# A change to a kernel

A Trainium2 kernel in raw Bass. Each change is traced through the code before it is run; then its result is given, and at the end why.

## The inputs

From the reference program:

~~~python
kernel_name = 'mk_metaformer_d2_conv_nchw128_r4_ab1854'
~~~

The reference program's inputs, by name, type and shape:

~~~text
x: float32 [2, 32, 64, 64]
L0_conv_e0b0c1: float32 [32, 32, 3, 3]
L0_conv_e0b0c2: float32 [32, 32, 3, 3]
L0_conv_e0b1c1: float32 [32, 32, 3, 3]
L0_conv_e0b1c2: float32 [32, 32, 3, 3]
L0_conv_e1b0c1: float32 [32, 32, 3, 3]
L0_conv_e1b0c2: float32 [32, 32, 3, 3]
L0_conv_e1b0ds: float32 [32, 32, 1, 1]
L0_conv_e1b1c1: float32 [32, 32, 3, 3]
L0_conv_e1b1c2: float32 [32, 32, 3, 3]
L0_conv_e2b0c1: float32 [32, 32, 3, 3]
L0_conv_e2b0c2: float32 [32, 32, 3, 3]
L0_conv_e2b0ds: float32 [32, 32, 1, 1]
L0_conv_e2b1c1: float32 [32, 32, 3, 3]
L0_conv_e2b1c2: float32 [32, 32, 3, 3]
L0_conv_dec0w: float32 [32, 32, 2, 2]
L0_conv_dec1w: float32 [32, 32, 2, 2]
L0_ffn_gate_w: float32 [16, 32]
L0_ffn_gate_b: float32 [16]
L0_ffn_weight1: float32 [16, 33, 128]
L0_ffn_weight2: float32 [16, 129, 32]
L1_conv_Wv: float32 [32, 32]
L1_conv_bv: float32 [32]
L1_conv_Wom: float32 [32, 108]
L1_conv_bom: float32 [108]
L1_conv_Wo: float32 [32, 32]
L1_conv_gamma: float32 [32]
L1_conv_beta: float32 [32]
L1_conv_Wc: float32 [32, 32]
L1_ffn_gate_w: float32 [16, 32]
L1_ffn_gate_b: float32 [16]
L1_ffn_weight1: float32 [16, 33, 128]
L1_ffn_weight2: float32 [16, 129, 32]
~~~

## The kernel

This version passes the check below. Parts that the changes do not touch are left out, as marked.

~~~python
import itertools
from contextlib import ExitStack
import numpy as np
import concourse.bass as bass
from concourse import mybir
F32 = mybir.dt.float32
I32 = mybir.dt.int32
ALU = mybir.AluOpType
ACT = mybir.ActivationFunctionType
AX_X = mybir.AxisListType.X
NI, C, HW = 2, 32, 64
R = 4
NY = HW // R
COLS = NI * NY * HW
BANK = 512
# ... lines 16 to 20 left out
G, K, CG = 4, 9, 8
SHIFT0 = -65
NSHIFT = 130
SPAN = 8
# ... lines 25 to 30 stand in the diff
VROWS = HW + SPAN - 1
VN = VROWS * CG
PY = TOP_SHIFT + VROWS
PX = TOP_SHIFT + 6 + 1 + HW
# ... lines 35 to 41 stand in the diff
S1 = ["e0b0c1", "e0b0c2", "e0b1c1", "e0b1c2", "e1b0c2", "e1b1c1", "e1b1c2", "e2b0c2", "e2b1c1", "e2b1c2"]
S2 = ["e1b0c1", "e2b0c1"]
DS = ["e1b0ds", "e2b0ds"]
# ... lines 45 to 47 left out
def columns(*sizes):
    at, out = 0, {}
    for name, n in sizes:
        out[name] = (at, at + n)
        at += n
    return out, at
# ... lines 54 to 60 stand in the diff
def constants():
    t = np.zeros((128, NCONST), np.float32)
    def put(name, a):
        lo, hi = CONST[name]
        t[:a.shape[0], lo:hi] = a
# ... lines 66 to 82 left out
    put("half", np.tile(np.eye(2).reshape(1, 4), (128, 1)))
    put("eps6", np.full((128, 1), 1e-6))
    put("eps5", np.full((128, 1), 1e-5))
    put("stack", p[:, None] % 64 == np.arange(64)[None])
    put("ones", np.ones((128, 128)))
    steps = SHIFT0 + np.arange(NSTEPS)
# ... lines 89 to 112 stand in the diff
        def sb(name, shape, dt=F32):
            return ctx.enter_context(nc.sbuf_tensor(name, shape, dt))
        def sem(name):
            return ctx.enter_context(nc.semaphore(name))
        planes = nc.dram_tensor("planes", [NI * G * PLANE], F32, kind="Internal").ap()
        X = sb("X", [128, COLS])
        cst = sb("cst", [128, NCST])
        Wo_bd = sb("Wo_bd", [128, 128])
        Wc_bd = sb("Wc_bd", [128, 128])
# ... lines 122 to 136 stand in the diff
            lo, hi = CONST[name]
            return cst[0:parts, lo:hi]
        ident = const("ident")
# ... lines 140 to 180 left out
        HY = SPAN * SLOTS * HW
        hy = area(8960, 2 * HY)
        ax = area(19200, 4 * SLOTS * HW).rearrange("p (b j t) -> p b j t", b=2, j=2)
        SHT = U
# ... lines 185 to 206 stand in the diff
        psA = ctx.enter_context(nc.psum_tensor("psA", [128, COLS], F32))
        psW = ctx.enter_context(nc.psum_tensor("psW", [128, 2, BANK], F32))
        T0 = ctx.enter_context(nc.psum_tensor("T0", [128, BANK], F32))
        T1 = ctx.enter_context(nc.psum_tensor("T1", [128, BANK], F32))
        x_in, ln_cst_in, cst_in, raw_in, small_in = [sem("x_in0"), sem("x_in1")], sem("ln_cst_in"), sem("cst_in"), sem("raw_in"), sem("small_in")
        ffn_in = sem("ffn_in")
# ... lines 213 to 228 left out
        f_pt, f_pts, f_pool, f_own, f_sum, f_rep = (sem("f_pt"), sem("f_pts"), sem("f_pool"), sem("f_own"),
                                                    sem("f_sum"), sem("f_rep"))
        f_spread, f_bd, f_h, f_hb, f_ht = sem("f_spread"), sem("f_bd"), sem("f_h"), sem("f_hb"), sem("f_ht")
        f_gelu, f_o, f_ob, f_ot, f_obs, f_y = (sem("f_gelu"), sem("f_o"), sem("f_ob"), sem("f_ot"), sem("f_obs"),
                                               sem("f_y"))
        f_one = sem("f_one")
# ... lines 235 to 241 stand in the diff
        v_loaded = [sem("v_loaded0"), sem("v_loaded1")]
        p_ready, w_sum, w_zeroed, m_ready, acc_sum, pe_turn = (sem("p_ready"), sem("w_sum"), sem("w_zeroed"),
                                                               sem("m_ready"), sem("acc_sum"), sem("pe_turn"))
        act_turn, dve_turn, sp_turn = sem("act_turn"), sem("dve_turn"), sem("sp_turn")
        d_smp, d_turn, d_val, d_wo, d_st, d_agg, d_mean, d_dev, d_varm = (
            sem("d_smp"), sem("d_turn"), sem("d_val"), sem("d_wo"), sem("d_st"), sem("d_agg"), sem("d_mean"), sem("d_dev"),
# ... lines 248 to 256 left out
        def windows(t, n, y0, ny, step=1, dx=0, w=None):
# ... lines 258 to 261 left out
        CONVS = [("e0b0c1", A[0], A[1], None, None, 64), ("e0b0c2", A[1], A[2], A[0], None, 64),
# ... lines 263 to 267 left out
        CHUNKS, FIRST_CHUNK = [], []
# ... lines 269 to 274 left out
        def psum_view(j):
            i, n, y0, ny = CHUNKS[j]
# ... lines 277 to 286 left out
        block = ctx.enter_context(nc.Block())
# ... lines 288 to 294 stand in the diff
            return psA[:, 1024 * b:1024 * b + 1024].rearrange("p (n s y) -> p n s y", n=NI, s=SPAN)
        def acc_bank(g):
            return ln_bank(g)[:, 0:BANK]
        def offsets(axis, g):
            return OM[:, (axis * G + g) * K:(axis * G + g + 1) * K, :].rearrange("p k y -> p (k y)")
        def hold(eng, value, lo, hi, reg=None, at_least=None, at_most=None):
            reg = reg or eng.alloc_register(f"held{next(held)}")
            if at_most is None and at_least is None:
                eng.reg_mov(reg, value)
                return eng.snap(reg, min_val=lo, max_val=hi)
            raw_value = scratch_of(eng)
            eng.reg_mov(raw_value, value)
            if at_most is not None:
                eng.reg_alu(reg if at_least is None else raw_value, eng.snap(raw_value), at_most, op=ALU.min)
            if at_least is not None:
                eng.reg_alu(reg, eng.snap(raw_value), at_least, op=ALU.max)
            return eng.snap(reg, min_val=lo, max_val=hi)
# ... lines 312 to 317 left out
        def registers(eng, *names):
            regs = {}
            for name in names:
                regs[name] = eng.alloc_register(name)
                eng.reg_mov(regs[name], 0)
            return regs
# ... lines 324 to 330 left out
        def spans(eng, ylo, yhi):
            tall = hold(eng, yhi - ylo + SPAN, SPAN, NSHIFT + SPAN, at_least=SPAN)
            return hold(eng, tall >> 3, 1, MAX_SPANS, at_most=MAX_SPANS)
# ... lines 334 to 352 stand in the diff
                return g, own[0], hold(eng, own[1] + ic * SPAN + SPAN, 0, TOP_SHIFT, reg=regs["next_y"], at_most=TOP_SHIFT), ic + 1
            return (hold(eng, more * -1 + (g + 1), g, g + 1, reg=regs["next_g"]),
                    hold(eng, more * (own[0] - after[0]) + after[0], 0, TOP_SHIFT, reg=regs["next_x"]),
                    hold(eng, more * (own[1] + ic * SPAN + SPAN - after[1]) + after[1], 0, TOP_SHIFT, reg=regs["next_y"],
                         at_most=TOP_SHIFT), None)
# ... lines 358 to 370 left out
        def dcn_sync(sp, l, regs):
# ... lines 372 to 385 left out
            def load_rows(b, g, x, y):
                for j in range(2):
                    src = bass.AP(planes.tensor, g * PLANE + x * PROW + y * CG + j * PROW,
# ... lines 389 to 403 stand in the diff
                m, nc_ = turns(sp, xlo, xhi), spans(sp, ylo, yhi)
                with sp.Fori(0, nc_) as ic:
                    y = hold(sp, ylo + ic * SPAN, 0, TOP_SHIFT, at_most=TOP_SHIFT)
# ... lines 407 to 411 left out
                    ng, nx, ny, _ = following(sp, regs, g, ic, nc_, (xlo, ylo), after)
# ... lines 413 to 418 stand in the diff
            for n in range(NI):
                for r in range(R):
                    src = bass.AP(x.tensor, n * C * HW * HW + r * HW, [[HW * HW, C], [R * HW, NY], [1, HW]])
                    sp.dma_start(X[32 * r:32 * r + 32, n * 1024:(n + 1) * 1024].rearrange(
                        "p (y x) -> p y x", x=HW), src).then_inc(x_in[n], 16)
            sp.dma_start(cst[:, FIRST_CONST:], consts[:, FIRST_CONST:NCST]).then_inc(cst_in, 16)
            sp.wait_ge(biases_zero, 1)
            for r in range(R):
                rows = slice(32 * r, 32 * r + 32)
                sp.dma_start(Wcat[rows], wcat).then_inc(small_in, 16)
                sp.dma_start(biases[32 * r:32 * r + 2], bias_rows.rearrange("h (t j) -> h t j", t=3)).then_inc(small_in, 16)
                sp.dma_start(wraw[rows, 0, :], wo).then_inc(small_in, 16)
                sp.dma_start(wraw[rows, 1, :], wct).then_inc(small_in, 16)
            sp.dma_start(tap_lut[:, :], tap_table).then_inc(small_in, 16)
# ... lines 433 to 439 stand in the diff
            for q in range(NQ):
                sp.wait_ge(x_upd, 3 * NQ + q + 1)
                n, half = divmod(q, 2)
# ... lines 443 to 449 left out
        def _(pool):
# ... lines 451 to 472 left out
            for ro in range(2):
                rows = slice(64 * ro, 64 * ro + 32)
# ... lines 475 to 525 left out
        def ln_bank(q):
            return [psW[:, 0], psW[:, 1], T0, T1][q]
# ... lines 528 to 552 left out
        def ln_dve(dve, i, src, ready, dst, after=None):
# ... lines 554 to 637 left out
        BOTTOM = ((slice(0, 32), 0), (slice(32, 64), 1), (slice(64, 96), 1), (slice(96, 128), 1))
# ... lines 639 to 884 left out
        def om_out(i, r):
            y0, ny = OM_GROUPS[i]
            rows = slice(R * y0 + r, R * (y0 + ny - 1) + r + 1, R)
# ... lines 888 to 890 left out
        def dcn_pe(pe, l, regs):
# ... lines 892 to 894 left out
            for i, (y0, ny) in enumerate(OM_GROUPS):
# ... lines 896 to 903 left out
                for r in range(R):
                    rows = slice(32 * r, 32 * r + 32)
                    pe.matmul(om_bank(i, r)[:, 0:140 * ny], const("ones")[rows],
                              biases[rows, 0:ny, :].rearrange("p t j -> p (t j)"), start=True, stop=False,
                              skip_group_check=True, tile_position=(32 * r, 0))
                for t in range(ny):
                    for r in range(R):
                        rows = slice(32 * r, 32 * r + 32)
# ... lines 912 to 923 left out
            clear(acc_bank(3))
            pe.wait_ge(d_spread, 2 * (l + 1))
# ... lines 926 to 989 stand in the diff
                if b % 4 == 3:
                    mm.then_inc(d_turn, 1)
            pe.wait_ge(d_val, NQ * (l + 1))
            for q in range(NQ):
                pe.matmul(bank(psA, q), Wo_bd[:, :], bank(VAL, q), start=True, stop=True).then_inc(d_wo, 1)
# ... lines 995 to 1008 left out
        def dcn_act(act, l, regs):
# ... lines 1010 to 1019 left out
            def hats(dst, src, at, done):
# ... lines 1021 to 1025 left out
                if done is not ax_ready:
                    act.sem_inc(act_turn, 1)
                act.activation(dst, dst, ACT.Relu, bias=1.0, scale=-1.0).then_inc(done, 1)
            def pair_hats(b, g, x):
                hats(ax[:, b, :, 0:TAPS], planes_of[:, bass.ds(g * TAPS, TAPS)], x, ax_ready)
            def row_hats(to, g, y, s0, n, done):
# ... lines 1032 to 1039 stand in the diff
                    .then_inc(w_zeroed, 1)
            group = [group_range(act, g) for g in range(G)]
            to = hold(act, (act.snap(regs["spans"]) & 1) * HY, 0, HY)
            pair_hats(0, 0, group[0][0])
# ... lines 1044 to 1050 stand in the diff
                m, nc_ = turns(act, xlo, xhi), spans(act, ylo, yhi)
                with act.Fori(0, nc_) as ic:
# ... lines 1053 to 1066 stand in the diff
            act.wait_ge(acc_sum, act.snap(regs["steps"]) + LEAD)
# ... lines 1068 to 1073 stand in the diff
                act.activation(dst, src, ACT.Copy).then_inc(d_val, 1)
            act.wait_ge(d_varm, l + 1)
            act.wait_ge(d_dev, 3 * l + 3)
            act.activation(small[:, 11:12], T1[:, 0:1], ACT.Sqrt, bias=const("eps5")).then_inc(d_std, 1)
# ... lines 1078 to 1085 left out
        def dcn_dve(dve, l, regs):
# ... lines 1087 to 1115 left out
            def step(ins):
                ins.then_inc(d_cmp, 1)
                own[0] += 1
            def settle():
                dve.wait_ge(d_cmp, OWN_STEPS * l + own[0])
# ... lines 1121 to 1129 left out
                step(dve.tensor_scalar(step_cmp[:, h], const("steps", 72)[:, NSTEPS * h:NSTEPS * (h + 1)],
                                       extreme[0:72, h:h + 1], None, ALU.is_le))
# ... lines 1132 to 1145 left out
                ins = dve.tensor_copy(ends_of[:, h], v[0:1].rearrange("p (a g) -> p a g", a=2))
            ins.then_inc(d_rng, 1)
# ... lines 1148 to 1183 stand in the diff
                h = hy[:, bass.ds(to + k * (HY // 4), HY // 4)].rearrange("p (s t) -> p s t", s=2)[:, :, 0:TAPS]
                dve.wait_ge(first_hats, 4 * l + k + 1)
                ins = dve.tensor_tensor(h, h, masks.rearrange("p (s t) -> p s t", s=1).broadcast_to([128, 2, TAPS]), ALU.mult)
            step(ins)
            settle()
# ... lines 1189 to 1251 stand in the diff
            dve.wait_ge(acc_sum, dve.snap(regs["steps"]) + LEAD)
# ... lines 1253 to 1258 stand in the diff
                dve.tensor_copy(dst, src).then_inc(d_val, 1)
            for q in range(NQ):
                dve.wait_ge(d_wo, NQ * l + q + 1)
                dve.bn_stats(stats[:, q, :], bank(psA, q)).then_inc(d_st, 1)
# ... lines 1263 to 1279 left out
            if l == 1:
                for q in range(NQ):
                    dve.wait_ge(d_bn, NQ + q + 1)
                    dve.tensor_tensor(rows_of(Zt, q), rows_of(Zt, q), block_rows(SHT, q), ALU.add).then_inc(d_zs, 1)
                for q in range(NQ):
                    dve.wait_ge(d_wc, q + 1)
                    dve.tensor_tensor(bank(X, q), bank(X, q), bank(psA, q), ALU.add).then_inc(x_upd, 1)
        LN_FOR = [(0, x_loaded, "eps6"), (1, x_updated(0), "eps5"), (2, x_updated(1), "eps6"),
                  (3, x_updated(2), "eps5")]
# ... lines 1289 to 1295 stand in the diff
            ln_pe(pe, 1, X, x_updated(0))
# ... lines 1297 to 1301 left out
            ffn_pe(pe, 1)
# ... lines 1303 to 1309 stand in the diff
            act.wait_ge(cst_in, 16)
# ... lines 1311 to 1317 left out
        @block.vector
# ... lines 1319 to 1326 stand in the diff
                dve.memset(bot[:, :, 0:nb, 0:w:w - 1], 0.0).then_inc(borders, 1)
# ... lines 1328 to 1340 left out
def prepare(inputs):
# ... lines 1342 to 1345 left out
    ds = np.stack([a("L0_conv_" + n)[:, :, 0, 0] for n in DS]).transpose(2, 0, 1).reshape(C, 64)
# ... lines 1347 to 1349 left out
    def planes(t):
        n = t.shape[0]
        off = t[:, :, 0:18].reshape(n, G, 3, 3, 2).transpose(0, 4, 1, 3, 2)
        mask = t[:, :, 18:27].reshape(n, 1, G, 3, 3).transpose(0, 1, 2, 4, 3)
        return np.concatenate([off, mask], axis=1).reshape(n, 108)
# ... lines 1355 to 1357 left out
    arrays = {
# ... lines 1359 to 1372 left out
        "bias_rows": np.stack([np.tile(bias, 3), np.tile(tap, 3)]),
# ... lines 1374 to 1386 left out
~~~

## The check

Each version is built for the chip and then run in the instruction-level simulator with its race detector on. The run must end, and the outputs must be finite and agree with the reference within bounds. A version can fail by a data race, a semaphore race, a deadlock, NaN or inf, wrong values, a read of memory that it has not written, or a refusal by the build. The simulator fills memory that was never written with NaN and refuses most reads of bytes that still belong to an earlier tile. The race detector takes semaphore waits and drains, with what follows from them, as order. Queue order serves between TensorE's matmuls and transposes, except in the row-tile case below; on another engine it does not order a compute instruction's write after an earlier compute instruction's read, whatever the distance. It also counts as data races, when nothing orders them, two engines on one PSUM bank and 32-partition quadrant, reads included; two matmuls from different row tiles of one tiling mode into one bank and quadrant; and two Pool instructions in which different Q7 cores both read or both write the same 16 partitions, the cores being counted from each operand's start partition. A wait on an engine's compute instruction covers its earlier compute instructions. Most reads of SBUF or PSUM bytes last written under another tensor's name are refused, padding included.

## Change 1, to the kernel above

~~~diff
--- before.py
+++ after.py
@@ -25,6 +25,7 @@
 MAX_SPANS = (NSHIFT + SPAN - 1) // SPAN
 MAX_PAIRS = NSHIFT // 2 + 1
 MIN_TURNS = 2
+NWORD = MAX_PAIRS * G * MAX_SPANS
 TOP_SHIFT = NSHIFT - 1
 SLOTS = K + 1
 TAPS = K * HW
@@ -35,7 +36,7 @@
 PROW = PY * CG
 PLANE = PX * PROW
 NSTEPS = NSHIFT - 1
-LEAD = 2
+LEAD = 4
 ZERO_REPEATS = 16
 ZERO = NI * G * PLANE // (128 * ZERO_REPEATS)
 BN_S = float(1.0 / np.sqrt(1.0 + 0.001))
@@ -54,7 +55,7 @@
 CONST, NCONST = columns(
     ("ident", 128), ("chan_mean", 128), ("chan_mean4", 4), ("eps6", 1), ("eps5", 1), ("row_mean", 128), ("same_expert", 128), ("to_expert", 32),
     ("from_expert", 128), ("quarter", 4), ("parity", 2), ("rowsel", 4), ("colsel", 4), ("half", 4),
-    ("stack", 64), ("ones", 128), ("steps", 2 * NSTEPS), ("shift", NSHIFT + 14), ("unit", 4), ("bit", K),
+    ("stack", 64), ("ones", 128), ("steps", 2 * NSTEPS), ("shift", NSHIFT + 14), ("unit", 2), ("span", MAX_SPANS), ("bit", K),
     ("own_quarter", 8), ("own_expert", 64))
 NCST = CONST["own_quarter"][0]
 FIRST_CONST = CONST["row_mean"][0]
@@ -89,24 +90,23 @@
     low = np.where(steps > SHIFT0, steps, FAR)
     put("steps", np.tile(np.concatenate([low, steps]), (128, 1)))
     put("shift", np.tile(-(SHIFT0 + np.arange(NSHIFT + 14)), (128, 1)))
-    put("unit", np.stack([2 * p + 1, 2 * p, SPAN * p + SPAN - 1, SPAN * p], axis=1))
-    put("bit", np.tile(2 ** np.arange(K), (128, 1)))
+    put("unit", np.stack([2 * p + 1, 2 * p], axis=1))
+    put("span", np.tile(SPAN * np.arange(MAX_SPANS), (128, 1)))
+    put("bit", np.tile(2 ** np.arange(K) + 2048, (128, 1)))
     return t
 def tap_lists():
-    t = np.zeros((1 << K, 2), np.int32)
+    t = np.zeros(1 << K, np.int64)
     for mask in range(1 << K):
         taps = [k for k in range(K) if mask >> k & 1]
         if len(taps) == K:
             taps = taps[1:]
-        word = 0
         for i in range(0, len(taps), 2):
             a, b = taps[i], taps[i + 1] if i + 1 < len(taps) else K
-            word |= (a | (K - b) << 4) << 4 * i
-        t[mask] = word, max((bin(mask).count("1") + 1) // 2, 1)
+            t[mask] |= (a | (K - b) << 4) << 4 * i
         if not taps:
-            t[mask, 0] = K
-    assert t.min() >= 0
-    return t.reshape(1, 2 << K)
+            t[mask] = K
+    assert 0 <= t.min() and t.max() < 1 << 31
+    return t.astype(np.int32).reshape(1, 1 << K)
 def metaformer_kernel(nc, x, convw, gate_w, gate_b, w1, w2, w2b, wcat, wo, gamma, beta,
                       wct, consts, tap_table, bias_rows, out):
     with ExitStack() as ctx:
@@ -122,15 +122,12 @@
         Wcat = sb("Wcat", [128, 140])
         biases = sb("biases", [128, 3, 140])
         wraw = sb("wraw", [128, 2, C])
-        tap_lut = sb("tap_lut", [1, 2 << K], I32)
+        tap_lut = sb("tap_lut", [1, 1 << K], I32)
         vecs = sb("vecs", [128, 2])
         stats = sb("stats", [128, 4, 6])
         small = sb("small", [128, 16])
         ranges = sb("ranges", [1, 4 * G], I32)
-        taps_x = sb("taps_x", [1, G, MAX_PAIRS], I32)
-        taps_y = sb("taps_y", [1, G, MAX_SPANS], I32)
-        rows_y = sb("rows_y", [1, G, MAX_PAIRS], I32)
-        arena = sb("arena", [128, 47240])
+        arena = sb("arena", [128, 47300])
         def area(at, n):
             return arena[:, at:at + n]
         def const(name, parts=128):
@@ -185,22 +182,27 @@
         T2 = area(25344, COLS)
         VAL = area(27392, COLS)
         Zt = area(29440, COLS)
-        Pt = area(34680, 4096).rearrange("p (b i t) -> p b i t", b=2, i=2)
-        Mt = area(38776, 2048).rearrange("p (i t) -> p i t", i=2)
+        Pt = area(34680, 2048).rearrange("p (i h t) -> p i h t", i=2, h=2)
+        Mt = area(36728, 2048).rearrange("p (i h t) -> p i h t", i=2, h=2)
         Vt = area(40824, 2 * NI * VN).rearrange("p (b n t) -> p b n t", b=2, n=NI)
         seen = area(43100, 144)
         tally = area(43244, 2)
+        words = area(26800, NWORD)[0:1, :].bitcast(I32)
+        unit_words = area(45000, G * MAX_SPANS).bitcast(I32)
+        reach = area(45068, 2 * G * MAX_SPANS * K).rearrange("p (h g i k) -> p h g i k", h=2, g=G, k=K)
+        unit_taps = area(46292, G * MAX_SPANS)
+        unit_rows = area(46360, 4 * G * MAX_SPANS).rearrange("p (h t) -> p h t", h=4)
         spread_in = area(43246, 144)[0:72, :].rearrange("p (h j) -> p h j", h=2)
         step_cmp = area(43390, 2 * NSTEPS)[0:72, :].rearrange("p (h s) -> p h s", h=2)
         extreme = area(43650, 2)
         box = area(43652, 144).rearrange("p (h a k) -> p h a k", h=2, k=K)
         base, top = area(43796, 8), area(43804, 8)
         rel = area(43812, 144).rearrange("p (h a k) -> p h a k", h=2, k=K)
-        in_reach = area(43956, 72).rearrange("p (a k) -> p a k", k=K)
-        tap_bits = area(44028, 72).rearrange("p (a k) -> p a k", k=K)
+        in_reach = area(43956, 36).rearrange("p (a k) -> p a k", k=K)
+        low_end = area(44064, 36).rearrange("p (a k) -> p a k", k=K)
+        tap_bits = area(44028, 36).rearrange("p (a k) -> p a k", k=K)
         row_ends = area(44100, 72).rearrange("p (h a k) -> p h a k", h=2, k=K)
         ends = area(44172, 8).rearrange("p (h g) -> p h g", h=2)
-        columns_of = area(44180, 12)
         first_mark = area(44193, 1)[0:1, :]
         zero_bank = area(44200, BANK)
         zeros = area(28112, ZERO)
@@ -235,7 +237,7 @@
         d_om, d_act, d_dve, d_vst = sem("d_om"), sem("d_om_act"), sem("d_om_dve"), sem("d_vst")
         d_seen, d_tr, d_spread, d_bc, d_rng, d_cmp = (sem("d_seen"), sem("d_tr"), sem("d_spread"), sem("d_bc"),
                                                       sem("d_rng"), sem("d_cmp"))
-        d_cols, d_flat, d_words = sem("d_cols"), sem("d_flat"), sem("d_words")
+        d_cols, d_words, words_read = sem("d_cols"), sem("d_words"), sem("words_read")
         pads_zero, z_bank = sem("pads_zero"), sem("z_bank")
         hat_abs, hat_y, hy_ready, ax_ready, first_hats, first_used = (
             sem("hat_abs"), sem("hat_y"), sem("hy_ready"), sem("ax_ready"), sem("first_hats"), sem("first_used"))
@@ -288,7 +290,7 @@
         OM_GROUPS = [(0, 3), (3, 3), (6, 3), (9, 3), (12, 3), (15, 1)]
         NOM = len(OM_GROUPS)
         OM_ACT = OM_DVE = 4 * NOM
-        OWN_STEPS = 20
+        OWN_STEPS = 36
         def om_bank(i, r):
             return ln_bank(r) if i % 2 == 0 else bank(psA, r)
         def w_bank(b):
@@ -334,19 +336,20 @@
         def load(eng, reg, table, at):
             eng.reg_load(reg, table[0:1, bass.ds(at, 1)])
             return eng.snap(reg, min_val=0, max_val=(1 << 31) - 1)
-        def tap_mask(eng, regs, g, ip, ic):
-            x = load(eng, regs["word_a"], taps_x[:, g, :], ip)
-            y = load(eng, regs["word_b"], taps_y[:, g, :], ic)
-            eng.reg_alu(regs["mask"], x, y, op=ALU.bitwise_and)
-            return eng.snap(regs["mask"], min_val=0, max_val=(1 << K) - 1)
-        def row_steps(eng, regs, g, ip, ic):
-            w = load(eng, regs["word_a"], rows_y[:, g, :], ip)
-            first = hold(eng, (w & 255) - ic * SPAN, 0, SPAN - 1, reg=regs["row"], at_least=0, at_most=SPAN - 1)
-            last = hold(eng, (w >> 8) - ic * SPAN, 1, SPAN, reg=regs["last"], at_most=SPAN, at_least=first + 1)
-            twice = hold(eng, last - first + 1, 2, SPAN + 1, reg=regs["last"], at_least=2)
-            count = hold(eng, twice >> 1, 1, SPAN // 2, reg=regs["rows"], at_least=1)
-            first = hold(eng, first, 0, SPAN - 2, reg=regs["row"], at_most=SPAN - count * 2, at_least=0)
-            return first, count
+        def unit_word(eng, regs, at, name="word"):
+            return load(eng, regs[name], words, at)
+        def row_pairs(eng, word, reg):
+            return hold(eng, word >> 16 & 15, 1, SPAN // 2, reg=reg, at_least=1, at_most=SPAN // 2)
+        def tap_pairs(eng, word, reg):
+            return hold(eng, word >> 12 & 15, 1, 5, reg=reg, at_least=1, at_most=5)
+        def next_spans(eng, regs, g, ic, nc):
+            here = ic + g * MAX_SPANS
+            if g == G - 1:
+                return hold(eng, here + 1, 0, G * MAX_SPANS - 1, reg=regs["after"], at_most=G * MAX_SPANS - 1)
+            more = hold(eng, ic + 1 < nc, 0, 1, reg=regs["more"])
+            return hold(eng, more * (here + 1 - (g + 1) * MAX_SPANS) + (g + 1) * MAX_SPANS, 0, G * MAX_SPANS - 1,
+                        reg=regs["after"], at_least=0, at_most=G * MAX_SPANS - 1)
+        UNIT = G * MAX_SPANS
         def following(eng, regs, g, ic, nc, own, after):
             more = hold(eng, ic + 1 < nc, 0, 1, reg=regs["more"]) if g < G - 1 else None
             if g == G - 1:
@@ -389,15 +392,17 @@
                                   [[PROW, HW], [G * PLANE, NI], [1, VN]])
                     sp.dma_start(Vt[64 * j:64 * j + 64, b], src).then_inc(v_loaded[b], 16)
             def weighed(g, ip, ic):
-                _, count = row_steps(sp, regs, g, ip, ic)
-                sp.reg_add(regs["steps"], regs["steps"], count * 2)
+                count = row_pairs(sp, unit_word(sp, regs, ip * UNIT + (ic + g * MAX_SPANS)), regs["rows"])
+                sp.reg_add(regs["steps"], regs["steps"], count * 4)
                 sp.reg_add(regs["units"], regs["units"], 1)
                 sp.wait_ge(m_ready, sp.snap(regs["steps"]))
             group = [group_range(sp, g) for g in range(G)]
             for b in range(2):
                 load_rows(b, 0, group[0][0] + 2 * b, group[0][2])
             sp.reg_add(regs["units"], regs["units"], 2)
-            sp.wait_ge(d_words, l + 1)
+            sp.wait_ge(d_cols, l + 1)
+            sp.dma_start(words.rearrange("p (i w) -> p i w", w=UNIT), unit_words[0:MAX_PAIRS, :]).then_inc(d_words, 16)
+            sp.wait_ge(d_words, 16 * (l + 1))
             for g in range(G):
                 xlo, xhi, ylo, yhi = group[g]
                 after = (group[g + 1][0], group[g + 1][2]) if g < G - 1 else None
@@ -413,6 +418,7 @@
                     for b in range(2):
                         weighed(g, m * 2 + (b - 2), ic)
                         load_rows(b, ng, nx + 2 * b, ny)
+            sp.sem_inc(words_read, 1)
         @block.sync
         def _(sp):
             sp.dma_start(cst[:, 0:FIRST_CONST], consts[:, 0:FIRST_CONST]).then_inc(ln_cst_in, 16)
@@ -433,7 +439,7 @@
             sp.dma_start(vecs[:, 0:1], bass.AP(gamma.tensor, 0, [[0, R], [1, C], [1, 1]])).then_inc(small_in, 16)
             sp.dma_start(vecs[:, 1:2], bass.AP(beta.tensor, 0, [[0, R], [1, C], [1, 1]])).then_inc(small_in, 16)
             load_ffn(sp, 0)
-            regs = registers(sp, "steps", "units", "word_a", "row", "last", "rows", "more", "next_g", "next_x", "next_y", "x")
+            regs = registers(sp, "steps", "units", "word", "rows", "more", "next_g", "next_x", "next_y", "x")
             for l in range(2):
                 dcn_sync(sp, l, regs)
             load_ffn(sp, 1)
@@ -926,64 +932,57 @@
             pe.matmul(ln_bank(1)[:, 0:144], const("ones", 72), spread_in.rearrange("p h j -> p (h j)"), start=True, stop=True,
                       skip_group_check=True).then_inc(d_bc, 1)
             clear(acc_bank(0))
-            pe.wait_ge(d_cols, l + 1)
-            for g in range(G):
-                for at, col, w in ((ln_bank(2)[0:1, MAX_PAIRS * g:MAX_PAIRS * (g + 1)], g, MAX_PAIRS),
-                                   (ln_bank(2)[0:1, 300 + MAX_SPANS * g:300 + MAX_SPANS * (g + 1)], 4 + g, MAX_SPANS),
-                                   (ln_bank(1)[0:1, 144 + MAX_PAIRS * g:144 + MAX_PAIRS * (g + 1)], 8 + g, MAX_PAIRS)):
-                    mm = pe.matmul(at, columns_of[:, col:col + 1], ident[:, 0:w], start=True, stop=True,
-                                   skip_group_check=True)
-            mm.then_inc(d_flat, 1)
-            pe.wait_ge(d_words, l + 1)
             clear(acc_bank(1))
             clear(acc_bank(2))
             if l == 0:
                 pe.sem_inc(w_sum, LEAD)
                 pe.sem_inc(acc_sum, LEAD)
                 pe.sem_inc(w_zeroed, 2)
-            def sums(g, ip, ic, b):
-                mask = tap_mask(pe, regs, g, ip, ic)
-                load(pe, regs["pairs"], tap_lut, mask * 2 + 1)
+            pe.wait_ge(d_words, 16 * (l + 1))
+            def sums(at, b):
+                word = unit_word(pe, regs, at)
+                row_pairs(pe, word, regs[f"rows{b}"])
+                pairs = tap_pairs(pe, word, regs["pairs"])
                 pe.wait_ge(w_zeroed, pe.snap(regs["units"]) + 1)
                 pe.sem_inc(pe_turn, 1)
                 pe.reg_add(regs["units"], regs["units"], 1)
-                with pe.Fori(0, pe.snap(regs["pairs"], min_val=1, max_val=5)):
-                    for i in range(2):
-                        pe.wait_ge(p_ready, pe.snap(regs["taps"]) + (i + 1))
+                with pe.Fori(0, pairs):
+                    for i, h in itertools.product(range(2), range(2)):
+                        pe.wait_ge(p_ready, pe.snap(regs["taps"]) + (2 * i + h + 1))
                         pe.sem_inc(pe_turn, 1)
                         for n in range(NI):
                             rows = slice(64 * n, 64 * n + 64)
                             for j in range(2):
-                                at = 1024 * b + BANK * n
-                                mm = pe.matmul(psA[64 * j:64 * j + 64, at:at + BANK], ident[rows, rows],
-                                               Pt[rows, b, i, BANK * j:BANK * (j + 1)], start=False, stop=True,
+                                at = 1024 * b + BANK * n + BANK // 2 * h
+                                mm = pe.matmul(psA[64 * j:64 * j + 64, at:at + BANK // 2], ident[rows, rows],
+                                               Pt[rows, i, h, BANK // 2 * j:BANK // 2 * (j + 1)], start=False, stop=True,
                                                skip_group_check=True, tile_position=(64 * n, 64 * j))
                         mm.then_inc(w_sum, 1)
-                    pe.reg_add(regs["taps"], regs["taps"], 2)
-            def accumulate(g, ip, ic):
-                _, count = row_steps(pe, regs, g, ip, ic)
-                with pe.Fori(0, count):
-                    for i in range(2):
-                        pe.wait_ge(m_ready, pe.snap(regs["steps"]) + (i + 1))
+                    pe.reg_add(regs["taps"], regs["taps"], 4)
+            def accumulate(g, b):
+                with pe.Fori(0, pe.snap(regs[f"rows{b}"], min_val=1, max_val=SPAN // 2)):
+                    for i, h in itertools.product(range(2), range(2)):
+                        pe.wait_ge(m_ready, pe.snap(regs["steps"]) + (2 * i + h + 1))
                         for n in range(NI):
-                            mm = pe.matmul(acc_bank(g)[64 * n:64 * n + 64], const("stack"),
-                                           Mt[:, i, BANK * n:BANK * (n + 1)], start=False, stop=True,
+                            mm = pe.matmul(acc_bank(g)[64 * n:64 * n + 64, BANK // 2 * h:BANK // 2 * (h + 1)], const("stack"),
+                                           Mt[:, i, h, BANK // 2 * n:BANK // 2 * (n + 1)], start=False, stop=True,
                                            skip_group_check=True, tile_position=(0, 64 * n))
                         mm.then_inc(acc_sum, 1)
-                    pe.reg_add(regs["steps"], regs["steps"], 2)
+                    pe.reg_add(regs["steps"], regs["steps"], 4)
             for g in range(G):
                 xlo, xhi, ylo, yhi = group_range(pe, g)
                 m, nc_ = turns(pe, xlo, xhi), spans(pe, ylo, yhi)
                 with pe.Fori(0, nc_) as ic:
-                    sums(g, 0, ic, 0)
+                    here = ic + g * MAX_SPANS
+                    sums(here, 0)
                     with pe.Fori(1, m) as i:
-                        sums(g, i * 2 - 1, ic, 1)
-                        accumulate(g, i * 2 - 2, ic)
-                        sums(g, i * 2, ic, 0)
-                        accumulate(g, i * 2 - 1, ic)
-                    sums(g, m * 2 - 1, ic, 1)
-                    accumulate(g, m * 2 - 2, ic)
-                    accumulate(g, m * 2 - 1, ic)
+                        sums((i * 2 - 1) * UNIT + here, 1)
+                        accumulate(g, 0)
+                        sums(i * 2 * UNIT + here, 0)
+                        accumulate(g, 1)
+                    sums((m * 2 - 1) * UNIT + here, 1)
+                    accumulate(g, 0)
+                    accumulate(g, 1)
             pe.wait_ge(d_smp, NQ * (l + 1))
             for b in range(NY):
                 mm = pe.transpose(psA[:, 128 * b:128 * b + 128], SMP[:, 128 * b:128 * b + 128], ident)
@@ -1032,8 +1031,8 @@
                 dst = hy[:, bass.ds(to + s0 * (SLOTS * HW), n * SLOTS * HW)].rearrange("p (s t) -> p s t", s=n)
                 hats(dst[:, :, 0:TAPS], planes_of[:, bass.ds(g * TAPS + G * TAPS, TAPS)], y + s0, done)
             def clear_weights(b, g, ip, ic):
-                _, count = row_steps(act, regs, g, ip, ic)
-                act.reg_add(regs["steps"], regs["steps"], count * 2)
+                count = row_pairs(act, unit_word(act, regs, ip * UNIT + (ic + g * MAX_SPANS)), regs["rows"])
+                act.reg_add(regs["steps"], regs["steps"], count * 4)
                 act.wait_ge(m_ready, act.snap(regs["steps"]))
                 act.activation(psA[:, 1024 * b:1024 * b + 1024].rearrange("p (n t) -> p n t", n=NI),
                                zero_bank.rearrange("p (n t) -> p n t", n=1).broadcast_to([128, NI, BANK]), ACT.Copy)\
@@ -1044,7 +1043,7 @@
             for k in range(4):
                 row_hats(to, 0, group[0][2], 2 * k, 2, first_hats)
             pair_hats(1, 0, group[0][0] + 2)
-            act.wait_ge(d_words, l + 1)
+            act.wait_ge(d_words, 16 * (l + 1))
             for g in range(G):
                 xlo, xhi, ylo, yhi = group[g]
                 after = (group[g + 1][0], group[g + 1][2]) if g < G - 1 else None
@@ -1053,14 +1052,14 @@
                     act.reg_add(regs["spans"], regs["spans"], 1)
                     to = hold(act, (act.snap(regs["spans"]) & 1) * HY, 0, HY)
                     ng, nx, ny, _ = following(act, regs, g, ic, nc_, (xlo, ylo), after)
-                    row_hats(to, ng, ny, 0, SPAN // 2, hat_y)
+                    for half in range(2):
+                        row_hats(to, ng, ny, SPAN // 2 * half, SPAN // 2, hat_y)
                     act.wait_ge(first_used, act.snap(regs["spans"]))
                     with act.Fori(1, m) as i:
                         for b in range(2):
                             x = hold(act, xlo + i * 4 + 2 * b, 0, TOP_SHIFT + 6, reg=regs["x"], at_most=TOP_SHIFT + 6)
                             pair_hats(b, g, x)
                             clear_weights(b, g, i * 2 + (b - 2), ic)
-                    row_hats(to, ng, ny, SPAN // 2, SPAN // 2, hat_y)
                     for b in range(2):
                         pair_hats(b, ng, nx + 2 * b)
                         clear_weights(b, g, m * 2 + (b - 2), ic)
@@ -1068,6 +1067,7 @@
             for g in range(1, G, 2):
                 dst, src = smp_out(g)
                 act.activation(dst, src, ACT.Copy).then_inc(d_smp, 1)
+            act.wait_ge(words_read, l + 1)
             for k in range(1, NQ, 2):
                 act.wait_ge(d_turn, NQ * l + k + 1)
                 dst, src = val_out(k)
@@ -1148,36 +1148,57 @@
             step(dve.tensor_tensor(rel, box, base.rearrange("p (h a k) -> p h a k", h=1, k=1).broadcast_to([128, 2, 8, K]),
                                    ALU.subtract))
             settle()
-            unit = const("unit")
-            for a in range(2):
-                step(dve.tensor_scalar(tap_bits[:, 4 * a:4 * a + 4], rel[:, 0, 4 * a:4 * a + 4], unit[:, 2 * a:2 * a + 1], None,
-                                       ALU.is_le))
-            settle()
-            for a in range(2):
-                step(dve.scalar_tensor_tensor(out=in_reach[:, 4 * a:4 * a + 4], in0=rel[:, 1, 4 * a:4 * a + 4],
-                                              scalar=unit[:, 2 * a + 1:2 * a + 2], in1=tap_bits[:, 4 * a:4 * a + 4],
-                                              op0=ALU.is_ge, op1=ALU.mult))
-            settle()
+            unit, span = const("unit"), const("span").rearrange("p (g i k) -> p g i k", g=1, k=1).broadcast_to(
+                [128, G, MAX_SPANS, K])
+            def along(t, *at):
+                return t[(slice(None),) + at].rearrange("p (g i) k -> p g i k", i=1).broadcast_to([128, G, MAX_SPANS, K])
+            step(dve.tensor_scalar(tap_bits, rel[:, 0, 0:G], unit[:, 0:1], None, ALU.is_le))
+            step(dve.tensor_scalar(low_end, rel[:, 0, G:2 * G], 1.0 - SPAN, None, ALU.add))
+            step(dve.tensor_tensor(reach[:, 1], along(rel, 1, slice(G, 2 * G)), span, ALU.is_ge))
+            settle()
+            step(dve.tensor_tensor(reach[:, 0], along(low_end), span, ALU.is_le))
+            step(dve.scalar_tensor_tensor(out=in_reach, in0=rel[:, 1, 0:G], scalar=unit[:, 1:2], in1=tap_bits,
+                                          op0=ALU.is_ge, op1=ALU.mult))
+            settle()
+            step(dve.tensor_tensor(reach[:, 0], reach[:, 0], reach[:, 1], ALU.mult))
             step(dve.tensor_tensor(tap_bits, in_reach, const("bit").rearrange("p (a k) -> p a k", a=1).broadcast_to(
-                [128, 8, K]), ALU.mult))
+                [128, G, K]), ALU.mult))
             for h, v in enumerate((-200.0, 1.0)):
-                step(dve.scalar_tensor_tensor(out=row_ends[:, h], in0=rel[:, h, 4:8], scalar=v, in1=in_reach[:, 0:4],
+                step(dve.scalar_tensor_tensor(out=row_ends[:, h], in0=rel[:, h, G:2 * G], scalar=v, in1=in_reach,
                                               op0=ALU.add, op1=ALU.mult))
             settle()
+            step(dve.tensor_tensor(reach[:, 1], reach[:, 0], along(tap_bits), ALU.mult))
             step(dve.tensor_reduce(ends[:, 0], row_ends[:, 0], AX_X, ALU.min))
             step(dve.tensor_reduce(ends[:, 1], row_ends[:, 1], AX_X, ALU.max))
-            dve.tensor_reduce(columns_of[:, 0:8], tap_bits, AX_X, ALU.add)
-            settle()
-            step(dve.tensor_scalar(ends[:, 0], ends[:, 0], 200.0, None, ALU.add))
-            settle()
-            dve.scalar_tensor_tensor(out=columns_of[:, 8:12], in0=ends[:, 1], scalar=256.0, in1=ends[:, 0], op0=ALU.mult,
+            settle()
+            step(dve.tensor_reduce(unit_taps, reach[:, 1], AX_X, ALU.add))
+            starts = const("span").rearrange("p (g i) -> p g i", g=1).broadcast_to([128, G, MAX_SPANS])
+            for h in range(2):
+                step(dve.tensor_tensor(unit_rows[:, h].rearrange("p (g i) -> p g i", g=G),
+                                       ends[:, h].rearrange("p (g i) -> p g i", i=1).broadcast_to([128, G, MAX_SPANS]),
+                                       starts, ALU.subtract))
+            settle()
+            first, last, height, count = [unit_rows[:, h] for h in range(4)]
+            step(dve.tensor_scalar(first, first, 200.0, 0.0, ALU.add, ALU.max))
+            step(dve.tensor_scalar(last, last, float(SPAN), 0.0, ALU.min, ALU.max))
+            step(dve.tensor_scalar(unit_taps, unit_taps, 2048.0, 4096.0, ALU.add, ALU.max))
+            settle()
+            step(dve.tensor_scalar(first, first, float(SPAN - 1), None, ALU.min))
+            settle()
+            step(dve.tensor_tensor(height, last, first, ALU.subtract))
+            settle()
+            step(dve.tensor_scalar(count, height, 3.0, 1.0, ALU.is_ge, ALU.add))
+            settle()
+            for v in (5.0, 7.0):
+                step(dve.scalar_tensor_tensor(out=count, in0=height, scalar=v, in1=count, op0=ALU.is_ge, op1=ALU.add))
+                settle()
+            step(dve.tensor_scalar(last, count, -2.0, float(SPAN), ALU.mult, ALU.add))
+            step(dve.scalar_tensor_tensor(out=unit_taps, in0=count, scalar=65536.0, in1=unit_taps, op0=ALU.mult, op1=ALU.add))
+            settle()
+            step(dve.tensor_tensor(first, first, last, ALU.min))
+            settle()
+            dve.scalar_tensor_tensor(out=unit_words, in0=first, scalar=1048576.0, in1=unit_taps, op0=ALU.mult,
                                      op1=ALU.add).then_inc(d_cols, 1)
-            dve.wait_ge(d_flat, l + 1)
-            dve.tensor_copy(taps_x[:, :, :], ln_bank(2)[0:1, 0:G * MAX_PAIRS].rearrange("p (g i) -> p g i", g=G))
-            dve.tensor_copy(taps_y[:, :, :], ln_bank(2)[0:1, 300:300 + G * MAX_SPANS].rearrange("p (g i) -> p g i", g=G))
-            dve.tensor_copy(rows_y[:, :, :], ln_bank(1)[0:1, 144:144 + G * MAX_PAIRS].rearrange("p (g i) -> p g i", g=G))\
-                .then_inc(d_words, 1)
-            dve.wait_ge(d_words, l + 1)
             masks = OM.rearrange("p j y -> p (j y)")[:, 2 * G * TAPS:2 * G * TAPS + TAPS]
             to = hold(dve, (dve.snap(regs["spans"]) & 1) * HY, 0, HY)
             for k in range(4):
@@ -1189,63 +1210,83 @@
             assert own[0] == OWN_STEPS, own[0]
             if l == 0:
                 dve.wait_ge(pads_zero, 2)
-            def weights(g, ip, ic, b, rows_at):
-                mask = tap_mask(dve, regs, g, ip, ic)
-                load(dve, regs["list"], tap_lut, mask * 2)
-                load(dve, regs["pairs"], tap_lut, mask * 2 + 1)
-                dve.reg_mov(regs["gate"], dve.snap(regs["ended"]) + LEAD)
+            def fetch(b, at):
+                word = unit_word(dve, regs, at, f"word{b}")
+                dve.reg_load(regs[f"list{b}"], tap_lut[0:1, bass.ds(word & 511, 1)])
+            def word_held(b):
+                return dve.snap(regs[f"word{b}"], min_val=0, max_val=(1 << 23) - 1)
+            def plan_rows(b):
+                row_pairs(dve, word_held(b), regs["rows"])
+                hold(dve, word_held(b) >> 20 & 7, 0, SPAN - 2, reg=regs["first"])
+            def weights(b, rows_at, next_at):
                 dve.reg_mov(regs["ended"], dve.snap(regs["taps"]))
                 dve.reg_add(regs["hats"], regs["hats"], 1)
                 dve.wait_ge(ax_ready, dve.snap(regs["hats"]))
                 dve.sem_inc(dve_turn, 1)
-                with dve.Fori(0, dve.snap(regs["pairs"], min_val=1, max_val=5)):
-                    w = dve.snap(regs["list"])
+                with dve.Fori(0, dve.snap(regs[f"pairs{b}"], min_val=1, max_val=5)):
+                    w = dve.snap(regs[f"list{b}"], min_val=0, max_val=(1 << 31) - 1)
                     slots = (hold(dve, (w & 15) * HW, 0, K * HW, reg=regs["slot0"]),
                              hold(dve, (w >> 4 & 15) * -HW + K * HW, 0, K * HW, reg=regs["slot1"]))
-                    for i in range(2):
-                        along_y = hy[:, bass.ds(rows_at, HY)].rearrange("p (j s t) -> p j s t", j=1, s=SPAN)[
-                            :, :, :, bass.ds(slots[i], HW)]
+                    for i, h in itertools.product(range(2), range(2)):
+                        along_y = hy[:, bass.ds(rows_at + h * (HY // 2), HY // 2)].rearrange(
+                            "p (j s t) -> p j s t", j=1, s=SPAN // 2)[:, :, :, bass.ds(slots[i], HW)]
                         along_x = ax[:, b].rearrange("p j (s t) -> p j s t", s=1)[:, :, :, bass.ds(slots[i], HW)]
-                        dve.wait_ge(w_sum, dve.snap(regs["gate"]) + i)
-                        dve.tensor_tensor(Pt[:, b, i].rearrange("p (j s y) -> p j s y", j=2, s=SPAN),
-                                          along_y.broadcast_to([128, 2, SPAN, HW]), along_x.broadcast_to([128, 2, SPAN, HW]),
-                                          ALU.mult).then_inc(p_ready, 1)
-                    dve.reg_mov(regs["list"], w >> 8)
-                    dve.reg_add(regs["taps"], regs["taps"], 2)
-                    dve.reg_mov(regs["gate"], dve.snap(regs["taps"]) + (LEAD - 1))
-            def weigh(g, ip, ic, b, summed):
-                first, count = row_steps(dve, regs, g, ip, ic)
+                        dve.wait_ge(w_sum, dve.snap(regs["taps"]) + (2 * i + h + 1))
+                        dve.tensor_tensor(Pt[:, i, h].rearrange("p (j s y) -> p j s y", j=2, s=SPAN // 2),
+                                          along_y.broadcast_to([128, 2, SPAN // 2, HW]),
+                                          along_x.broadcast_to([128, 2, SPAN // 2, HW]), ALU.mult).then_inc(p_ready, 1)
+                        if (i, h) == (0, 0):
+                            fetch(1 - b, next_at)
+                    dve.reg_mov(regs[f"list{b}"], w >> 8)
+                    dve.reg_add(regs["taps"], regs["taps"], 4)
+            def weigh(b, summed):
+                dve.reg_mov(regs["step"], dve.snap(regs["first"]))
+                dve.reg_mov(regs["bound"], dve.snap(regs["rows"]))
                 dve.wait_ge(w_sum, dve.snap(summed) + LEAD)
                 dve.wait_ge(v_loaded[b], dve.snap(regs["loads"]) * 16 + (32 - 16 * b))
                 dve.reg_add(regs["loads"], regs["loads"], 1)
-                with dve.Fori(0, count) as t:
-                    for i in range(2):
-                        s = hold(dve, first + t * 2 + i, 0, SPAN - 1, reg=regs["step"])
-                        w = psA[:, 1024 * b:1024 * b + 1024].rearrange("p (n t) -> p n t", n=NI)[:, :, bass.ds(s * HW, HW)]
-                        dve.wait_ge(acc_sum, dve.snap(regs["steps"]) + (LEAD - 1 + i))
-                        dve.tensor_tensor(Mt[:, i].rearrange("p (n y c) -> p n y c", n=NI, c=CG),
-                                          Vt[:, b, :, bass.ds(s * CG, HW * CG)].rearrange("p n (y c) -> p n y c", c=CG),
-                                          w.rearrange("p n (y c) -> p n y c", c=1).broadcast_to([128, NI, HW, CG]),
+                with dve.Fori(0, dve.snap(regs["bound"], min_val=1, max_val=SPAN // 2)):
+                    s = dve.snap(regs["step"], min_val=0, max_val=SPAN - 2)
+                    for i, h in itertools.product(range(2), range(2)):
+                        w = psA[:, 1024 * b:1024 * b + 1024].rearrange("p (n t) -> p n t", n=NI)[
+                            :, :, bass.ds((s + i) * HW + HW // 2 * h, HW // 2)]
+                        v = Vt[:, b, :, bass.ds((s + i) * CG + HW // 2 * CG * h, HW // 2 * CG)]
+                        dve.wait_ge(acc_sum, dve.snap(regs["steps"]) + (2 * i + h + 1))
+                        dve.tensor_tensor(Mt[:, i, h].rearrange("p (n y c) -> p n y c", n=NI, c=CG),
+                                          v.rearrange("p n (y c) -> p n y c", c=CG),
+                                          w.rearrange("p n (y c) -> p n y c", c=1).broadcast_to([128, NI, HW // 2, CG]),
                                           ALU.mult).then_inc(m_ready, 1)
-                    dve.reg_add(regs["steps"], regs["steps"], 2)
+                        if (i, h) == (0, 0):
+                            tap_pairs(dve, word_held(b), regs[f"pairs{b}"])
+                        if (i, h) == (0, 1):
+                            plan_rows(1 - b)
+                    dve.reg_add(regs["steps"], regs["steps"], 4)
+                    dve.reg_add(regs["step"], regs["step"], 2)
+            dve.wait_ge(d_words, 16 * (l + 1))
+            fetch(0, 0)
+            tap_pairs(dve, word_held(0), regs["pairs0"])
+            plan_rows(0)
             for g in range(G):
                 xlo, xhi, ylo, yhi = group_range(dve, g)
                 m, nc_ = turns(dve, xlo, xhi), spans(dve, ylo, yhi)
                 with dve.Fori(0, nc_) as ic:
+                    here = ic + g * MAX_SPANS
                     done = dve.snap(regs["spans"])
                     rows_at = hold(dve, (done & 1) * HY, 0, HY)
                     dve.wait_ge(hy_ready, done * 2 + 1)
                     dve.sem_inc(dve_turn, 1)
-                    weights(g, 0, ic, 0, rows_at)
+                    weights(0, rows_at, here + UNIT)
                     dve.memset(first_mark, 0.0).then_inc(first_used, 1)
+                    tap_pairs(dve, word_held(1), regs["pairs1"])
+                    after = next_spans(dve, regs, g, ic, nc_)
                     with dve.Fori(1, m) as i:
-                        weights(g, i * 2 - 1, ic, 1, rows_at)
-                        weigh(g, i * 2 - 2, ic, 0, regs["ended"])
-                        weights(g, i * 2, ic, 0, rows_at)
-                        weigh(g, i * 2 - 1, ic, 1, regs["ended"])
-                    weights(g, m * 2 - 1, ic, 1, rows_at)
-                    weigh(g, m * 2 - 2, ic, 0, regs["ended"])
-                    weigh(g, m * 2 - 1, ic, 1, regs["taps"])
+                        weights(1, rows_at, i * 2 * UNIT + here)
+                        weigh(0, regs["ended"])
+                        weights(0, rows_at, i * 2 * UNIT + UNIT + here)
+                        weigh(1, regs["ended"])
+                    weights(1, rows_at, after)
+                    weigh(0, regs["ended"])
+                    weigh(1, regs["taps"])
                     dve.reg_add(regs["spans"], regs["spans"], 1)
             dve.reg_add(regs["hats"], regs["hats"], 2)
             dve.reg_add(regs["loads"], regs["loads"], 2)
@@ -1253,6 +1294,7 @@
             for g in range(0, G, 2):
                 dst, src = smp_out(g)
                 dve.tensor_copy(dst, src).then_inc(d_smp, 1)
+            dve.wait_ge(words_read, l + 1)
             for k in range(0, NQ, 2):
                 dve.wait_ge(d_turn, NQ * l + k + 1)
                 dst, src = val_out(k)
@@ -1289,7 +1331,7 @@
         @block.tensor
         def _(pe):
             pe.wait_ge(ln_cst_in, 16)
-            regs = registers(pe, "taps", "steps", "units", "word_a", "word_b", "mask", "pairs", "row", "last", "rows")
+            regs = registers(pe, "taps", "steps", "units", "word", "pairs", "rows0", "rows1")
             ln_pe(pe, 0, X, x_loaded)
             unet_pe(pe)
             pe.wait_ge(cst_in, 16)
@@ -1303,7 +1345,7 @@
         @block.scalar
         def _(act):
             act.wait_ge(ln_cst_in, 16)
-            regs = registers(act, "abses", "steps", "spans", "word_a", "row", "last", "rows", "more", "next_g", "next_x", "next_y", "x")
+            regs = registers(act, "abses", "steps", "spans", "word", "rows", "more", "next_g", "next_x", "next_y", "x")
             banded_act(act)
             ln_act(act, 0, "eps6")
             unet_act(act)
@@ -1319,8 +1361,8 @@
         def _(dve):
             dve.memset(biases[:, :, :], 0.0).then_inc(biases_zero, 1)
             dve.wait_ge(ln_cst_in, 16)
-            regs = registers(dve, "taps", "ended", "gate", "steps", "hats", "spans", "loads", "word_a", "word_b", "mask", "list",
-                             "pairs", "row", "last", "rows", "slot0", "slot1", "step")
+            regs = registers(dve, "taps", "ended", "steps", "hats", "spans", "loads", "word0", "word1", "list0", "list1", "pairs0",
+                             "pairs1", "first", "rows", "slot0", "slot1", "step", "bound", "more", "after")
             for top, bot in A + B + D:
                 nb, w = top.shape[2], top.shape[3]
                 dve.memset(top[:, :, 0:nb, 0:w:w - 1], 0.0).then_inc(borders, 1)
~~~

### Trace

1. Hunks in order.
 - Constants: `NWORD`, `LEAD` 2→4; columns `unit` 4→2, new `span` (17), `bit` gains 2048.
 - `tap_lists`: one word per mask, no pair count. `tap_lut` is halved.
 - Buffers: `taps_x`, `taps_y`, `rows_y` go; the arena is 47300. `Pt` and `Mt` become four quarter slots; `words`, `unit_words`, `reach`, `unit_taps`, `unit_rows`, `low_end` are new.
 - Semaphores: `d_flat` goes, `words_read` comes, `d_words` becomes a DMA count. `OWN_STEPS` 20→36.
 - Helpers: unit words replace `tap_mask` and `row_steps`.
 - SP: issues the words DMA, and at the end increments `words_read`.
 - PE: the flattening matmuls and their waits go; `sums` and `accumulate` work on half banks.
 - ACT: second-half `row_hats` moves earlier; `VAL` writes wait on `words_read`.
 - DVE: new word arithmetic; `weights` and `weigh` prefetch.
 - Register lists change.

2. Space. Removed per partition: 2048 B of `tap_lut` and 1056 + 272 + 1056 B of tables. Added: 60 columns of arena (240 B) and 15 constant columns (60 B). The total falls. `unit_words` is 45000..45068, `reach` 45068..46292 (2·4·17·9 = 1224), `unit_taps` to 46360, `unit_rows` to 46632, all inside 47300. Hidden `area` calls above 44712 cannot be checked.

3. Word encoding. Each tap adds 2^k + 2048, so a unit sums to mask + 2048·n. After `2048.0, ALU.add` and `4096.0, ALU.max`, bits 12 and up hold (n+1)//2, at least 1. With n = 9: 511 + 20480, and `>> 12 & 15` gives 5. With n = 0: 4096, mask 0, one pair, list word K, both slots the spare one. Row count sits at bit 16 (1..4) and `first` at bit 20 (at most 6). The maximum is below 2^23, exact in fp32. For nine taps the four stored pairs are shifted out and the fifth reads 0: tap 0 with the spare. This closes.

4. Rows. Height 3 gives count 2, 5 gives 3, 7 or 8 gives 4; `last = 8 - 2*count`, then `first = min(first, last)`. A full span: first 0, last 8, count 4, first 0. An empty one: first clamped to 7, last 0, height -7, count 1, first 6. Correct cover.

5. Own steps. Old part from `unit`: 2+2+1+2+2+1 = 10. New: 3+2+4+3+3+3+1+1+1+2+2+1 = 26. 20 - 10 + 26 = 36, equal to `OWN_STEPS`. Is `reach[:, 1]` overwritten while being read? A `settle()` stands between the product into `reach[:, 0]` and the new write. Closed.

6. Pipeline of quarter slots. With `LEAD` 4, DVE at taps = 0 waits `w_sum` ≥ 1..4, all pre-incremented. At taps = 4, slot 0 waits ≥ 5, which is the first PE sum. The slot is free exactly then. `acc_sum` and `Mt` follow the same count. `weigh` waits `summed + LEAD`, the full unit.

7. Prefetch. `weights(0)` fetches word1, then `pairs1` is formed. `weights(1)` fetches word0 of the next unit; `weigh(0)` uses rows already copied into `step` and `bound`, forms `pairs0` from the new word0, and plans rows from word1, still the current unit's. The next `weights(0)` may then overwrite word1. At a span's end `weights(1, rows_at, after)` brings the next span's first word and `weigh(1)` plans from word0. Consistent in the first, middle and last trips.

8. `words` lifetime. It covers 26800..31288 of partition 0, over `T2`, `VAL`, `zeros` and the front of `Zt`. `VAL` writes on ACT and DVE wait `words_read`; reads by PE, ACT and DVE precede `d_smp` and `d_turn`, on which those writes also depend. Whether SP waits on `planes_zero` before the DMA overwrites `zeros` is in the omitted part of `dcn_sync`. The DMA itself waits `d_cols` before reading `unit_words`, and readers wait `16 * (l + 1)`. Destination [1, 66, 68] against source [66, 68] names equal counts; how the builder compares the shapes is not shown.

9. Removed waits on PE. The new sequence is contiguous:
 `pe.matmul(ln_bank(1)[:, 0:144], const("ones", 72), spread_in...).then_inc(d_bc, 1)`, `clear(acc_bank(0))`, `clear(acc_bank(1))`, `clear(acc_bank(2))`.
 `acc_bank(1)` is `ln_bank(1)[:, 0:BANK]`, that is `psW[:, 1]`, the same bank and the same columns 0..143. Before the change, `pe.wait_ge(d_cols, l + 1)` and `pe.wait_ge(d_words, l + 1)` stood between the broadcast and `clear(acc_bank(1))`. `d_cols` was incremented by DVE after all range arithmetic, hence after its reads of the broadcast.

10. Does some other wait cover it? The broadcast has a consumer outside PE, since PE cannot read PSUM; `d_bc` exists to release it, and the values reach `extreme`, `step_cmp`, `ends_of` and `rel` on DVE. The reader's lines are omitted, but they must come after `d_bc`. PE does not wait for anything from that reader until `pe.wait_ge(d_words, 16 * (l + 1))`, now placed after all three clears. A wait inside `clear` is the only other chance: its body is left out, yet it is called for bank 3 and bank 0 too, around the broadcast itself, so a wait on the broadcast's reader inside it would block bank 3's clear before `d_bc` is raised. It takes only a bank, and nothing printed makes it special for bank 1.

11. Effect. The clear is a PE write into bank `psW[:, 1]` that can overlap the reader's PSUM read on the same quadrants. The Trainium skill's PSUM page says TensorE writing and another engine reading one bank and quadrant together collide, and asks for a semaphore guard by bank. PE's program order orders the clear after the matmul only, not after the foreign read. The detector sees an unordered write after read in both layers.

12. Remaining place: ACT's second `row_hats` half moved before `first_used`. It writes the alternate `hy` buffer, whose last reader belongs to the span before; ACT has already passed `m_ready` for that span's last units. Closed.

13. Weighing. The arithmetic, quarter-slot counts and prefetch hold. The removed `d_cols`/`d_words` waits leave `clear(acc_bank(1))` unordered against the read of the `d_bc` broadcast. That fault comes before the main sampling loop, in layer 0. The smaller risks are the omitted areas, the register budget and the DMA shape check. The forecast is a data race on PSUM bank `psW[:, 1]`.

Verdict before the run: it fails with a data race (chance of passing: 10 in 100).

### Result

The version failed with a data race.

~~~text
PsumBankConflict: PSUM bank conflict (core 0): DVE READ(psW) and the earlier PE WRITE(psW) both use PSUM bank 5, partitions 0-31, and nothing orders them: the earlier instruction is PE instruction #600 and engine DVE is only synchronized with PE instructions through #598.
Prior Instruction I-4979 :  PE Matmult out=[dt.float32@psW_set+512:[[1024, 128], [1, 512]]] in=[dt.float32@arena_set+44200:[[47300, 128], [1, 512]], dt.float32@cst_set:[[1318, 128], [1, 128]]] start_tensor_calc=True stop_tensor_calc=True tile_size=(128, 128) tile_position=(0, 0) 
Current Instruction I-15536 : DVE TensorCopy wait:S[d_bc]>=1 out=[dt.float32@arena_set+43652:[[47300, 128], [1, 144]]] in=[dt.float32@psW_set+512:[[1024, 128], [1, 144]]]  update:S[d_cmp]++1
~~~

## Trying a fix

Steps 9 to 11 found this. PE instruction #600 is the `clear(acc_bank(1))` matmul from `zero_bank` at arena 44200 into `psW_set+512`. The DVE TensorCopy to `box` (43652), released by `d_bc`, reads 144 columns there and is synchronized with PE only through #598. Restoring `d_cols` before the clear orders that read.

~~~diff
--- before.py
+++ after.py
@@ -933,4 +933,5 @@
                       skip_group_check=True).then_inc(d_bc, 1)
             clear(acc_bank(0))
+            pe.wait_ge(d_cols, l + 1)
             clear(acc_bank(1))
             clear(acc_bank(2))
~~~

DVE raises `d_cols` after the copy into `box`, so the clear of bank 1 follows the read in both layers, and bank 2 regains its old order too. No cycle arises: `d_cols` needs only `d_bc`, which PE has already issued, and its count is one per layer. No space is added. The remaining risk is a fault in the main loop or in the words DMA over `zeros`, `T2` and `VAL`, whose users are partly left out. Chance of passing: 70 in 100.

The patched version passed the check.

The pass confirms that `pe.wait_ge(d_cols, l + 1)` removes the reported conflict in the simulator; the patched version was not run on a chip. The patch cures the order. It gives up the overlap of the last two clears with the range arithmetic, since `d_cols` comes well after the copy into `box`. No run tested bank 2's clear alone. The forecast's "`d_cols` needs only `d_bc`" rests partly on left-out DVE lines.

## Why change 1 failed

The deciding rule is in the check's description: two engines on one PSUM bank and quadrant need an order, reads included. Before the change, the waits on `d_cols` and `d_words` protected the copy, though they stood there for the flattening matmuls and the word tables.

The Trainium skill's PSUM page makes the rule real on the chip: a TensorE write meeting a VectorE read there raises `PSUM_COLLISION`, and colliding reads mostly return wrong data. The clear could also wipe the ranges before they are copied. A run on a chip would go wrong whenever the two overlap or the clear lands first; no version was run there.

The trace in hindsight. Steps 9 to 11 decided it and named the bank and the writer. The DVE reader was left out and inferred from `d_bc`; the message confirms it as a TensorCopy. Step 10 is off where "the values reach `extreme`, `step_cmp`": the copy lands in `box`, and `extreme` is read on 72 rows, so both likely lie upstream, feeding `spread_in`. Step 11's "in both layers" follows from the code, but the message shows layer 0 alone. There the clear is the earlier access, so the detector saw a read after an unordered write, not the "write after read" of step 11. The recounts of steps 2 to 5 stand: 46632, 20480, count 4, 26 steps. The doubts of step 8 over `planes_zero` and the DMA shapes, and of step 2 over hidden areas, are settled for the simulator by the pass of the patched version.

To carry over. When a change removes a block from an engine's queue, list the waits that go with it and check whether a later access by that engine relied on them to follow another engine's access. In PSUM this goes by bank and quadrant, reads included. A matmul that raises a semaphore for its reader does not hold back the next matmul into the same bank.
